# A change to a kernel

A Trainium2 kernel in raw Bass. Each change is traced through the code before it is run; then its result is given, and at the end why.

## The inputs

From the reference program:

~~~python
kernel_name = 'mk_seq_postln_d2_jaxref_r8_7d7fcf'
~~~

The reference program's inputs, by name, type and shape:

~~~text
L0_attn_x: float32 [8, 256, 128]
L0_attn_Wq: float32 [128, 128]
L0_attn_bq: float32 [128]
L0_attn_Wk: float32 [128, 128]
L0_attn_bk: float32 [128]
L0_attn_Wv: float32 [128, 128]
L0_attn_bv: float32 [128]
L0_attn_Wo: float32 [128, 128]
L0_attn_bo: float32 [128]
L0_ffn_Ws: float32 [128, 8]
L0_ffn_bs: float32 [8]
L0_ffn_W1: float32 [8, 128, 512]
L0_ffn_b1: float32 [8, 512]
L0_ffn_W2: float32 [8, 512, 128]
L0_ffn_b2: float32 [8, 128]
L1_attn_Wq: float32 [128, 128]
L1_attn_bq: float32 [128]
L1_attn_Wl: float32 [128, 32]
L1_attn_bl: float32 [32]
L1_attn_Wk: float32 [32, 128]
L1_attn_bk: float32 [128]
L1_attn_Wv: float32 [32, 128]
L1_attn_bv: float32 [128]
L1_attn_Wo: float32 [128, 128]
L1_attn_bo: float32 [128]
L1_ffn_keys: float32 [16, 128]
L1_ffn_w1: float32 [16, 512, 128]
L1_ffn_b1: float32 [16, 512]
L1_ffn_w2: float32 [16, 128, 512]
L1_ffn_b2: float32 [16, 128]
L1_ffn_rw: float32 [16, 128]
L1_ffn_rb: float32 [16]
~~~

## The kernel

This version passes the check below. Parts that the changes do not touch are left out, as marked.

~~~python
from contextlib import ExitStack
import numpy as np
import concourse.bass as bass
from concourse import mybir
F32 = mybir.dt.float32
F16 = mybir.dt.float16
BF16 = mybir.dt.bfloat16
I32 = mybir.dt.int32
ALU = mybir.AluOpType
ACT = mybir.ActivationFunctionType
AX = mybir.AxisListType
P = 128
TOK = 2048
NT = TOK // P
L = 256
NB = TOK // L
H = 16
HD = 8
HP = 32
NJ = H // 4
NROW = 3 * HD
# ... lines 22 to 24 left out
E0, E1 = 8, 16
# ... lines 26 to 29 left out
LAT = 32
# ... lines 31 to 38 left out
AHEAD = 3
NBITS = 30
# ... lines 41 to 43 left out
def program(nc, d):
    ctx = ExitStack()
    with ctx:
        def sb(name, shape, dt=F32):
            return ctx.enter_context(nc.sbuf_tensor(name, shape, dt))
        def sem(name):
            return ctx.enter_context(nc.semaphore(name))
        ident = sb("ident", [P, P])
        ident_h = sb("ident_h", [P, P], F16)
        tri = sb("tri", [P, P], BF16)
        ones_b = sb("ones_b", [P, P], BF16)
        ones = sb("ones", [P, P])
        bits = sb("bits", [P, NBITS // 2 * 3 * E0], I32)
        ropec = sb("ropec", [P, 2, HD])
        ropes = sb("ropes", [P, 2, HD])
        wqkv0 = sb("wqkv0", [P, 3 * P])
        braw = sb("braw", [3, 4 * P])
# ... lines 61 to 63 left out
        wo = [sb("wo0", [P, P]), sb("wo1", [P, P])]
        bo = [sb("bo0", [P, P]), sb("bo1", [P, P])]
        XB = sb("XB", [P, NT, P])
        wq1 = sb("wq1", [P, P])
        wl1 = sb("wl1", [P, LAT])
        bl1 = sb("bl1", [LAT, 1])
        wkv1 = sb("wkv1", [LAT + 1, 2 * P])
        ws0 = sb("ws0", [P, E0])
        bs0 = sb("bs0", [P, E0])
        keysT = sb("keysT", [P, E1])
        rwT = sb("rwT", [P, E1])
        rb = sb("rb", [P, E1])
        wr1 = sb("wr1", [P, E1])
        ksq = sb("ksq", [P, E1])
        br1 = sb("br1", [P, E1])
        b2 = [sb("b2_0", [E0, P]), sb("b2_1", [E1, P])]
        X = sb("X", [P, NT, P])
        XT = sb("XT", [P, TOK])
        Y = sb("Y", [P, NT, P])
# ... lines 83 to 86 left out
        xr = sb("xr", [P, 2, L])
        latT = sb("latT", [LAT + 1, L])
        qk = sb("qk", [P, 2, 2 * P])
        vraw = [sb(f"vraw{i}", [P, 2, P]) for i in range(2)]
        rt1 = sb("rt1", [P, 2, 2 * P])
        rt2 = sb("rt2", [P, 2, 2 * P])
        aug = [sb(f"aug{i}", [P, 2, 2 * H, HP], F16) for i in range(2)]
# ... lines 94 to 135 left out
        triX = sb("triX", [P, P + 1], BF16)
        triC = sb("triC", [P, P + 1], BF16)
        same_e = sb("same_e", [P, P], BF16)
        before = sb("before", [P, P], BF16)
# ... lines 140 to 149 left out
        selz = sb("selz", [P, 1 + E1 * NT], BF16)
# ... lines 151 to 164 left out
        tok = sb("tok", [P, 2, 1])
# ... lines 166 to 170 left out
        bank = [ctx.enter_context(nc.psum_tensor(f"bank{i}", [P, 512], F32)) for i in range(8)]
        half = [b[:, :].bitcast(F16) for b in bank]
# ... lines 173 to 178 stand in the diff
        lat_done = sem("lat_done")
        lat_ready = sem("lat_ready")
        proj_done = sem("proj_done")
        qkv_ready = sem("qkv_ready")
        rope_step = sem("rope_step")
        split_step = sem("split_step")
        aug_ready = sem("aug_ready")
        vaug_ready = sem("vaug_ready")
# ... lines 187 to 197 left out
        tq2_done = sem("tq2_done")
# ... lines 199 to 201 left out
        av_done = sem("av_done")
# ... lines 203 to 217 left out
        wr_ready = sem("wr_ready")
# ... lines 219 to 240 left out
        indj_ready = sem("indj_ready")
        ej_done = sem("ej_done")
# ... lines 243 to 249 stand in the diff
        idx_ready = sem("idx_ready")
        wc_ready = sem("wc_ready")
# ... lines 252 to 256 left out
        h_done = sem("h_done")
        gelu_done = sem("gelu_done")
# ... lines 259 to 265 stand in the diff
        sums_d = [[d["sum00"], d["sum01"]], [d["sum10"], d["sum11"]]]
        def wait_for(engine, semaphore, value):
            if not (isinstance(value, int) and value <= 0):
                engine.wait_ge(semaphore, value)
        def slot_steps(lay, engine, step):
# ... lines 271 to 273 left out
            with engine.Fori(1, J // 4 - 1) as jh:
# ... lines 275 to 278 left out
        def tile_expert(engine, lay, table, at, s, regs):
            top = (E0, E1)[lay] - 1
            if isinstance(at, int):
                return engine.value_load(table[0:1, at:at + 1], min_val=0, max_val=top)
            if s == 0:
                engine.load(regs, table[0:1, bass.ds(at, 4)])
            return engine.snap(regs[s], min_val=0, max_val=top)
# ... lines 286 to 310 stand in the diff
                src3 = d[f"w2_{lay}"][bass.ds(e, 1), :, :].rearrange("a (t p) c -> p (a t) c", p=P)
                at = bass.ds(e, 1)
                sp.dma_start(W[:, at, 0:WB].rearrange("p a f -> p (a f)"), src1).then_inc(w_in, 16)
                sp.dma_start(W[:, at, WB:W2AT].rearrange("p a f -> p (a f)"), src2).then_inc(w_in, 16)
# ... lines 315 to 330 stand in the diff
                        expert_weights(lay, n * bh + e)
            def tokens_out(lay):
                E = (E0, E1)[lay]
                tiles = lambda ap: ap.rearrange("(t p) c -> p t c", p=P)
                sp.wait_ge(xn_ready, NT * (2 * lay + 1))
                sp.dma_start(tiles(xs[lay][0:TOK, 0:P]), X[:, :, :]).then_inc(xs_in[lay], 16)
                sp.wait_ge(gate_ready, lay + 1)
# ... lines 338 to 344 stand in the diff
            for lay in range(2):
                sp.dma_start(xs[lay][TOK:ROWS, :], zero[:, 0:P + (E0, E1)[lay]]).then_inc(scratch_in, 16)
                for par in range(2):
                    sp.dma_start(sums_d[lay][par].rearrange("(t p) c -> p t c", p=P),
                                 zero[:, 0:P].unsqueeze(1).to_broadcast([P, NT + 1, P])).then_inc(scratch_in, 16)
            tokens_out(0)
            sp.wait_ge(xt_ready, 8)
# ... lines 352 to 354 left out
            sp.wait_ge(xn_ready, 4 * NT)
            sp.dma_start(out_v, X[:, :, :]).then_inc(out_done, 16)
            sp.wait_ge(out_done, 16)
        @block.gpsimd
        def _(pool):
            nc.gpsimd.memset(ones[:, :], 1.0)
            nc.gpsimd.memset(zero[:, :], 0.0)
            nc.gpsimd.memset(ones_b[:, :], 1.0)
            for i in range(2):
                nc.gpsimd.memset(aug[i][:, :, 0:H, NROW:HP], 0.0)
                nc.gpsimd.memset(aug[i][:, :, H:2 * H, NROW + 2:HP], 0.0)
                nc.gpsimd.memset(aug[i][:, :, H:2 * H, NROW:NROW + 2], MUNIT)
                nc.gpsimd.memset(vaug[i][:, :, :, HD + 1:HP], 0.0)
                nc.gpsimd.memset(KB[i][:, :, :, :].bitcast(I32), 0)
# ... lines 369 to 422 stand in the diff
                    pool.wait_ge(av_done, 4 * (g - 1))
                v = vraw[par][:, :, :].rearrange("p t (h x) -> p t h x", x=HD)
                one = ones[:, 0:HD].unsqueeze(1).unsqueeze(1).to_broadcast([P, 2, H, HD])
                nc.gpsimd.tensor_tensor(vaug[par][:, :, :, 0:HD], v, one, ALU.mult).then_inc(vaug_ready, 1)
# ... lines 427 to 435 stand in the diff
                if not (is_tile(lay, j - 1) or is_tile(lay, j + AHEAD)):
                    return
# ... lines 438 to 443 left out
                nc.gpsimd.tensor_tensor(hold[:, s:s + 1], ones[:, 0:1], ones[:, 0:1], ALU.mult).then_inc(held, 1)
                if is_tile(lay, j - 1):
                    nc.gpsimd.indirect_dma_start(sums_d[lay][(s - 1) % 2],
                                                 bass.IndirectOffsetOnAxis(idx_s[:, (s - 1) % 4:(s - 1) % 4 + 1], 0),
                                                 yo[:, (s - 1) % 4, :], None,
                                                 compute_op=ALU.add).then_inc(scattered[(s - 1) % 2], 16)
                if is_tile(lay, j + AHEAD):
                    q = (s + AHEAD) % 4
# ... lines 452 to 470 stand in the diff
                    i = 2 * ih
                    pool_iteration(lay, i, 0)
# ... lines 473 to 475 left out
                if lay == 1:
                    pool.wait_ge(xn_ready, 3 * NT)
                    nc.gpsimd.tensor_tensor(xsq[:, :, :], X[:, :, :], X[:, :, :], ALU.mult).then_inc(xsq_ready, 1)
# ... lines 479 to 482 left out
        def _(pe):
            def s1(lay, i, par, u):
# ... lines 485 to 491 left out
                if not (isinstance(i, int) and g == 0 and u < 2):
# ... lines 493 to 523 left out
            def bt(lay, b, pair):
                g = b + NB * lay
                pe.wait_ge(ot_ready, 2 * g + pair + 1)
                for t in range(2):
                    for jj in range(2):
                        at = P * (2 * t + jj)
                        last = nc.tensor.transpose(bank[M7][:, at:at + P], OT[:, pair, jj, P * t:P * t + P], ident[:, :])
                last.then_inc(bt_done, 1)
            def pe_iteration(lay, i, par, mx_on, soft_on, front_on, tail_on):
                g = i + NB * lay
                nxt = 1 - par
                for u in range(16):
# ... lines 536 to 539 left out
                    if u == 1 and soft_on:
                        pe.wait_ge(m_ready, g)
                        for j in range(NJ):
# ... lines 543 to 545 left out
                            if j % 2:
                                last.then_inc(tq2_done, 1)
# ... lines 548 to 560 left out
                    if u == 6 and tail_on:
                        pe.wait_ge(on_ready, 2 * (g - 2) + 2)
                        for t in range(2):
                            last = nc.tensor.transpose(bank[M7][:, P * t:P * t + P], on[:, t, :, :], ident[:, :])
                        last.then_inc(ox_done, 1)
                    if u == 9 and tail_on:
                        pe.wait_ge(ox_ready, g - 1)
                        for t in range(2):
                            last = nc.tensor.matmul(bank[M7][:, P * t:P * t + P], oxT[:, P * t:P * t + P], wo[lay][:, :],
# ... lines 570 to 579 left out
                    if u == 14 and soft_on:
                        if tail_on:
                            pe.wait_ge(y_ready, g - 1)
# ... lines 583 to 588 stand in the diff
                elif not (isinstance(b, int) and g == 0):
                    pe.wait_ge(tq_ready, g - 1)
                    if not (isinstance(b, int) and b <= 2):
# ... lines 592 to 611 stand in the diff
                                            start=False, stop=True)
                else:
                    nc.tensor.matmul(bank[M5][:, 0:P], tok, wq1[:, :], start=True, stop=False)
                    nc.tensor.matmul(bank[M5][:, 0:P], ones_b[0:3, :], bsplit[:, 3 * P:4 * P], start=False, stop=True)
                    last = nc.tensor.matmul(bank[M5][:, P:3 * P], latT[:, P * t:P * t + P], wkv1[:, :],
                                            start=True, stop=True)
                last.then_inc(proj_done, 1)
            def query_transposes(lay, b, par):
                g = b + NB * lay
                pe.wait_ge(aug_ready, g + 1)
                if not (isinstance(b, int) and b == NB - 1):
                    pe.wait_ge(qkv_ready, 2 * g + 4)
                for j in range(NJ):
                    for t in range(2):
                        last = nc.tensor.transpose(half[M5][:, L * j + P * t:L * j + P * t + P],
                                                   aug[par][:, t, 4 * j:4 * j + 4, :], ident_h[:, :])
                last.then_inc(tq_done, 1)
            def key_transposes(lay, b, par):
                g = b + NB * lay
                if not (isinstance(b, int) and b == 0):
                    pe.wait_ge(kb_act, 2 * g)
                    pe.wait_ge(kb_dve, 2 * g)
                for j in range(NJ):
                    for t in range(2):
                        last = nc.tensor.transpose(half[M6][:, L * j + P * t:L * j + P * t + P],
                                                   aug[par][:, t, H + 4 * j:H + 4 * j + 4, :], ident_h[:, :])
# ... lines 638 to 644 left out
            def logits(lay, w, E):
                pe.wait_ge(xt_ready, 8 * lay + 4)
                if lay == 1:
                    pe.wait_ge(wr_ready, 2)
# ... lines 649 to 666 left out
            def slot_table(lay):
# ... lines 668 to 676 left out
                nc.tensor.matmul(bank[6][:, 0:K], same_e[:, :], nrow[:, 0:K], start=True, stop=True).then_inc(ne_done, 1)
                pe.wait_ge(pad_ready, lay + 1)
                for k in range(K):
                    at = slice(8 + k, 9 + k)
# ... lines 681 to 685 left out
                    at = slice(16 + k, 17 + k)
# ... lines 687 to 697 left out
            def pe_slots(lay, j, s):
# ... lines 699 to 725 left out
                if is_tile(lay, j + 1):
                    q = (s + 1) % 4
# ... lines 728 to 735 stand in the diff
                if lay == 1:
                    pe.wait_ge(xt_ready, 8)
# ... lines 738 to 742 left out
                    front_latent(lay, 1, 1)
                front_proj(lay, 1, 1, 0)
# ... lines 745 to 750 stand in the diff
                    i = 2 * ih
                    pe_iteration(lay, i, 0, True, True, True, True)
# ... lines 753 to 758 left out
                if lay == 0:
                    logits(0, ws0, E0)
                    with pe.Fori(0, NBITS // 2) as it:
                        pe.wait_ge(cnt_ready, it + 1)
                        nc.tensor.matmul(bank[6][:, 0:3 * E0], ones_b[:, :], cnt[:, :], start=True,
                                         stop=True).then_inc(count_done, 1)
                    pe.wait_ge(cnt_ready, NBITS // 2 + 1)
                    nc.tensor.matmul(bank[6][:, 0:E0], ones_b[:, :], cnt[:, 0:E0], start=True,
                                     stop=True).then_inc(count_done, 1)
                    pe.wait_ge(tie_ready, 1)
                    nc.tensor.matmul(bank[7][:, 0:NT * E0], tri[:, :], eqb[:, :, :], start=True, stop=False)
                    nc.tensor.matmul(bank[7][:, 0:NT * E0], ones_b[:, :], cumb[:, :, :], start=False,
                                     stop=True).then_inc(rank_done, 1)
                else:
                    logits(1, wr1, E1)
                slot_table(lay)
                pe.wait_ge(w_in, 48 * (E0 + E1 * lay))
                slot_steps(lay, pe, lambda j, s: pe_slots(lay, j, s))
                gate_bias(lay, (E0, E1)[lay])
# ... lines 778 to 780 left out
        def _(act):
            def act_iteration(lay, i, par, mx_on, soft_on, front_on, tail_on):
                g = i + NB * lay
                nxt = 1 - par
                for u in range(16):
                    if u == 1 and soft_on:
                        for part in range(2):
                            act.wait_ge(tq2_done, 2 * g)
                            if part == 0 and not (isinstance(i, int) and g == 1):
                                act.wait_ge(st_done, 16 * (g - 1))
                            at = slice(2 * part, 2 * part + 2)
# ... lines 792 to 810 left out
                    if u == 7 and tail_on:
                        act.wait_ge(ox_done, g - 1)
                        nc.scalar.copy(oxT[:, :], bank[M7][:, 0:L]).then_inc(ox_ready, 1)
# ... lines 814 to 825 left out
            def lat_evac(b):
# ... lines 827 to 829 left out
                nc.scalar.activation(latT[0:LAT, :], bank[M5][0:LAT, 0:L], ACT.Identity,
                                     bias=bl1[:, 0:1]).then_inc(lat_ready, 1)
# ... lines 832 to 842 left out
            def front_evac(lay, b, par, t):
                g = b + NB * lay
                if t == 0 and lay == 0 and not (isinstance(b, int) and g == 0):
                    act.wait_ge(rope_step, 7 * g - 1)
                if t == 0 and lay == 1:
                    act.wait_ge(aug_ready, g - 1)
# ... lines 849 to 851 left out
                nc.scalar.copy(qk_of(lay, par)[:, t, :], bank[M5][:, 0:2 * P])
                nc.scalar.copy(vraw[par][:, t, :], bank[M5][:, 2 * P:3 * P]).then_inc(qkv_ready, 1)
# ... lines 854 to 856 left out
            def turn_evac(n):
                for c in range(0, 4, 2):
                    act.wait_ge(xt_done, 4 * n + c + 1)
                    nc.scalar.copy(XT[:, CH * c:CH * c + CH], bank[c][:, :]).then_inc(xt_ready, 1)
# ... lines 861 to 865 left out
            def act_slots(lay, j, s):
# ... lines 867 to 877 left out
                    wait_for(act, h_done, kd)
                    nc.scalar.copy(xsT[:, (s + 1) % 2, :], bank[(s + 1) % 2][:, 0:P]).then_inc(xsT_ready, 1)
# ... lines 880 to 889 stand in the diff
                if lay == 1:
                    lat_evac(1)
# ... lines 892 to 897 left out
                with act.Fori(1, NB // 2 - 1) as ih:
# ... lines 899 to 908 left out
                E = (E0, E1)[lay]
                nc.scalar.activation(pr[:, :, 0:E], lg[:, :, 0:E], ACT.Exp).then_inc(lexp_ready, 1)
                act.wait_ge(w_in, 48 * (E0 + E1 * lay))
# ... lines 912 to 918 left out
        def _(dve):
            steps = [0]
            def step(ins):
                steps[0] += 1
                ins.then_inc(rstep, 1)
                dve.wait_ge(rstep, steps[0])
            def dve_iteration(lay, i, par, mx_on, soft_on, front_on, tail_on):
                g = i + NB * lay
                nxt = 1 - par
                for u in range(16):
# ... lines 929 to 936 left out
                    if u == 10 and tail_on:
                        dve.wait_ge(pj_done, g - 1)
                        at = bass.ds(2 * (i - 2), 2)
                        nc.vector.tensor_tensor(Y[:, at, :], bank[M7][:, 0:2 * P].rearrange("p (t c) -> p t c", t=2),
                                                XB[:, at, :], ALU.add).then_inc(y_ready, 1)
# ... lines 942 to 947 left out
                if mx_on:
                    dve.wait_ge(s1_used, 16 * g + 16)
                    nc.vector.tensor_scalar(mneg[:, :, :], mx[:, :, :], -1.0 / MUNIT, None, ALU.mult).then_inc(m_step, 1)
                    dve.wait_ge(m_step, 2 * g + 1)
                    nc.vector.tensor_copy(aug[par][:, :, 0:H, NROW], mneg[:, :, :]).then_inc(m_step, 1)
                    dve.wait_ge(m_step, 2 * g + 2)
                    nc.vector.tensor_tensor(aug[par][:, :, 0:H, NROW + 1], mneg[:, :, :], aug[par][:, :, 0:H, NROW],
                                            ALU.subtract).then_inc(m_ready, 1)
# ... lines 956 to 968 left out
            def q_evac(lay, b, par):
# ... lines 970 to 973 left out
                nc.vector.tensor_copy(QT[par][:, :, :], half[M5]).then_inc(tq_ready, 1)
            def norm(lay, b, pair):
# ... lines 976 to 978 left out
                nc.vector.reciprocal(rden[:, pair, :], o[:, :, HD]).then_inc(rden_ready, 1)
# ... lines 980 to 987 left out
            def layernorm(n, src):
# ... lines 989 to 996 left out
                nc.vector.tensor_scalar(mv[:, :, 1], mv[:, :, 1], EPS, None, ALU.add).then_inc(var_ready, 1)
# ... lines 998 to 1001 left out
                for t in range(NT):
                    nc.vector.tensor_scalar(X[:, t, :], src[:, t, :], rstd[:, t:t + 1], nmr[:, t:t + 1], ALU.mult,
                                            ALU.add).then_inc(xn_ready, 1)
            def turn_evac(n):
                for c in range(1, 4, 2):
                    dve.wait_ge(xt_done, 4 * n + c + 1)
                    nc.vector.tensor_copy(XT[:, CH * c:CH * c + CH], bank[c][:, :]).then_inc(xt_ready, 1)
            def bc(ap, E):
                return ap.unsqueeze(2).to_broadcast([P, NT, E])
            def select_first_layer():
# ... lines 1012 to 1018 left out
                nc.vector.tensor_tensor(lgv, lgv, bc(col[:, :], E), ALU.subtract).then_inc(lsh_ready, 1)
# ... lines 1020 to 1027 left out
                with dve.Fori(0, NBITS // 2 // 3) as it:
                    for u in range(3):
# ... lines 1030 to 1040 left out
                        with nc.allow_low_precision(reason="counts up to 16"):
                            nc.vector.tensor_reduce(cnt[:, :], by_e(cmp_[:, :, :]), AX.X, ALU.add).then_inc(cnt_ready, 1)
                        dve.wait_ge(count_done, 3 * it + u + 1)
                        nc.vector.scalar_tensor_tensor(out=keep[:, :], in0=bank[6][:, 0:C], scalar=float(CAP),
                                                       in1=cand[:, :], op0=ALU.is_ge, op1=ALU.mult).then_inc(rstep, 1)
# ... lines 1046 to 1055 left out
                with nc.allow_low_precision(reason="counts up to 16"):
                    nc.vector.tensor_reduce(cnt[:, 0:E], by_e(gtm[:, :, 0:E]), AX.X, ALU.add).then_inc(cnt_ready, 1)
# ... lines 1058 to 1077 left out
                nc.vector.tensor_tensor(gv, gtm[:, :, 0:E], prv, ALU.mult).then_inc(gate_ready, 1)
            def select_second_layer():
# ... lines 1080 to 1090 left out
                nc.vector.tensor_tensor(lg[:, :, :], cum[0][:, :, :], bc(top8[:, :, 0], E),
                                        ALU.subtract).then_inc(lsh_ready, 1)
# ... lines 1093 to 1113 left out
                nc.vector.tensor_tensor(gate[:, :, :], gtm[:, :, :], bc(col2[:, :], E), ALU.mult).then_inc(gate_ready, 1)
            def sums(lay):
                dve.wait_ge(xs_in[lay], 32)
                for c in range(4):
                    dve.wait_ge(gb_done, 4 * lay + c + 1)
                    nc.vector.tensor_tensor(X[:, 4 * c:4 * c + 4, :], bank[c][:, :].rearrange("p (t c) -> p t c", c=P),
                                            X[:, 4 * c:4 * c + 4, :], ALU.add).then_inc(biased, 1)
# ... lines 1121 to 1146 left out
            def dve_slots(lay, j, s):
                kd = j + NJT[0] * lay
                E = (E0, E1)[lay]
# ... lines 1150 to 1156 left out
                if is_tile(lay, j + AHEAD):
                    q, at = (s + AHEAD) % 2, bass.ds(j + AHEAD, 1)
                    k2 = 2 * (kd + AHEAD)
                    dve.wait_ge(list_done, kd + AHEAD + 1)
                    nc.vector.tensor_scalar(hit[:, q, :], bank[6 + q][:, 0:P], slot_at[:, at], bank[6 + q][:, P:P + 1],
                                            ALU.is_le, ALU.add, accum_out=tok[:, q, :]).then_inc(lstep, 1)
                    dve.wait_ge(lstep, k2 + 1)
                    nc.vector.scalar_tensor_tensor(out=tpad[:, q, :], in0=tok[:, q, :], scalar=float(DUMMY),
                                                   in1=pcol[:, :], op0=ALU.is_ge, op1=ALU.mult).then_inc(lstep, 1)
                    dve.wait_ge(lstep, k2 + 2)
                    nc.vector.tensor_tensor(idx_all[:, at], tok[:, q, :], tpad[:, q, :], ALU.add)
                    nc.vector.tensor_tensor(idx_g[:, (s + AHEAD) % 4:(s + AHEAD) % 4 + 1], tok[:, q, :], tpad[:, q, :],
                                            ALU.add).then_inc(idx_ready, 1)
                if is_tile(lay, j - 1):
# ... lines 1171 to 1173 left out
                    nc.vector.tensor_copy(idx_s[:, (s - 1) % 4:(s - 1) % 4 + 1], idx_all[:, bass.ds(j - 1, 1)])
                    dve.wait_ge(eo_done, kd)
                    nc.vector.tensor_scalar(yo[:, (s - 1) % 4, :], bank[4 + q][:, 0:P], xg[:, (s - 1) % 4, bass.ds(e + P, 1)], None,
# ... lines 1177 to 1189 stand in the diff
            bias_next(nc.vector.tensor_copy(bpart[0][:, :], braw[:, :]), 1)
            bias_next(nc.vector.tensor_tensor(brest[:, :], braw[:, :], bpart[0][:, :], ALU.subtract), 2)
            bias_next(nc.vector.tensor_copy(bpart[1][:, :], brest[:, :]), 3)
            bias_next(nc.vector.tensor_tensor(bpart[2][:, :], brest[:, :], bpart[1][:, :], ALU.subtract), 4)
            bias_next(nc.vector.tensor_scalar(brest[:, :], bpart[0][:, :], ident[0:3, 0:1], None, ALU.mult), 5)
            for r in range(1, 3):
                out = bsplit if r == 2 else brest
# ... lines 1197 to 1202 stand in the diff
                dve.wait_ge(xb_ready, lay + 1)
                dve_iteration(lay, 0, 0, True, False, True, False)
                dve_iteration(lay, 1, 1, True, True, True, False)
                with dve.Fori(1, NB // 2 - 1) as ih:
# ... lines 1207 to 1209 left out
                dve_iteration(lay, NB - 2, 0, True, True, True, True)
                dve_iteration(lay, NB - 1, 1, True, True, False, True)
# ... lines 1212 to 1217 stand in the diff
                    select_first_layer()
                else:
                    dve.wait_ge(ksq_done, 1)
                    step(nc.vector.tensor_tensor(br1[:, :], rb[:, :], bank[6][:, 0:E1], ALU.subtract))
                    select_second_layer()
# ... lines 1223 to 1231 stand in the diff
def shape_constants():
    inv = (np.float32(1.0) / np.float32(10000.0) ** (np.arange(0, HD, 2, dtype=np.float32) / np.float32(HD))).astype(np.float32)
    ang = np.arange(L, dtype=np.float32)[:, None] * inv[None, :]
    cos, sin = np.cos(ang).astype(np.float32), np.sin(ang).astype(np.float32)
    lay = lambda a: np.ascontiguousarray(a.reshape(2, P, HD).transpose(1, 0, 2))
# ... lines 1237 to 1239 left out
    rows = np.arange(E1 * NT)
    first = (rows % NT == 0) & (rows > 0)
    return {
        "c_ident": np.eye(P, dtype=np.float32),
        "c_ident_h": np.eye(P, dtype=np.float16),
# ... lines 1245 to 1250 left out
        "c_bits": np.tile(np.repeat(bit, E0)[None, :], (P, 1)),
        "c_ropec": lay(np.concatenate([cos, cos], 1)),
        "c_ropes": lay(np.concatenate([-sin, sin], 1)),
    }
def kernel(**inputs):
# ... lines 1256 to 1259 left out
    x = a["L0_attn_x"].reshape(TOK, P)
# ... lines 1261 to 1283 left out
    zero, one = np.zeros((P, 1)), np.ones((P, 1))
# ... lines 1285 to 1296 left out
    for lay, E in ((0, E0), (1, E1)):
        d[f"xs{lay}"] = nc.dram_tensor(f"xs{lay}", (ROWS, P + E), F32, kind="Internal").ap()
        for par in range(2):
# ... lines 1300 to 1304 left out
~~~

## The check

Each version is built for the chip and then run in the instruction-level simulator with its race detector on. The run must end, and the outputs must be finite and agree with the reference within bounds. A version can fail by a data race, a semaphore race, a deadlock, NaN or inf, wrong values, a read of memory that it has not written, or a refusal by the build. The simulator fills memory that was never written with NaN and refuses most reads of bytes that still belong to an earlier tile. The race detector takes semaphore waits and drains, with what follows from them, as order. Queue order serves between TensorE's matmuls and transposes, except in the row-tile case below; on another engine it does not order a compute instruction's write after an earlier compute instruction's read, whatever the distance. It also counts as data races, when nothing orders them, two engines on one PSUM bank and 32-partition quadrant, reads included; two matmuls from different row tiles of one tiling mode into one bank and quadrant; and two Pool instructions in which different Q7 cores both read or both write the same 16 partitions, the cores being counted from each operand's start partition. A wait on an engine's compute instruction covers its earlier compute instructions. Most reads of SBUF or PSUM bytes last written under another tensor's name are refused, padding included.

## Change 1, to the kernel above

~~~diff
--- before.py
+++ after.py
@@ -173,6 +173,7 @@
         S1B, STB, OTB, M5, M6, M7 = (0, 1), (2, 3), 4, 5, 6, 7
         consts_in = sem("consts_in")
         weights_in = sem("weights_in")
+        first_in = sem("first_in")
         x_in = sem("x_in")
         zeroed = sem("zeroed")
         xr_ready = [sem("xr_ready0"), sem("xr_ready1")]
@@ -243,7 +244,7 @@
         ej_ready = sem("ej_ready")
         scratch_in = sem("scratch_in")
         xs_in = [sem("xs_in0"), sem("xs_in1")]
-        back_in = sem("back_in")
+        back_in = [sem("back_in0"), sem("back_in1")]
         ind_ready = sem("ind_ready")
         list_done = sem("list_done")
         lstep = sem("lstep")
@@ -259,7 +260,7 @@
         eo_done = sem("eo_done")
         yo_ready = sem("yo_ready")
         out_done = sem("out_done")
-        N_CONST, N_WEIGHT = 20, 17
+        N_FIRST, N_CONST, N_WEIGHT = 7, 16, 15
         def qk_of(lay, par):
             return (qk, rt1)[par] if lay == 1 else qk
         xs = [d["xs0"], d["xs1"]]
@@ -286,25 +287,76 @@
         def is_tile(lay, j):
             return not isinstance(j, int) or 0 <= j < NJT[lay]
         block = ctx.enter_context(nc.Block())
+        v4 = lambda t: t[:, :, :].rearrange("p t (h x) -> p t h x", x=HD)
+        def rope(engine, lay, b, par):
+            g = b + NB * lay
+            engine.wait_ge(qkv_ready, 2 * g + 2)
+            n = 2 * P // HD
+            cos = ropec[:, :, :].unsqueeze(2).to_broadcast([P, 2, n, HD])
+            sin = ropes[:, :, :].unsqueeze(2).to_broadcast([P, 2, n, HD])
+            hh = HD // 2
+            if not isinstance(b, int) or b > 0:
+                engine.wait_ge(aug_ready, g)
+            for t in range(2):
+                engine.tensor_tensor(v4(rt1)[:, t], v4(qk)[:, t], cos[:, t], ALU.mult).then_inc(rope_step, 1)
+                engine.tensor_tensor(v4(rt2)[:, t, :, 0:hh], v4(qk)[:, t, :, hh:HD], sin[:, t, :, 0:hh],
+                                        ALU.mult).then_inc(rope_step, 1)
+                engine.tensor_tensor(v4(rt2)[:, t, :, hh:HD], v4(qk)[:, t, :, 0:hh], sin[:, t, :, hh:HD],
+                                        ALU.mult).then_inc(rope_step, 1)
+            engine.wait_ge(rope_step, 7 * g + 6)
+            engine.tensor_tensor(rt1[:, :, :], rt1[:, :, :], rt2[:, :, :], ALU.add).then_inc(rope_step, 1)
+        def build_aug(engine, lay, b, par):
+            g = b + NB * lay
+            if isinstance(b, int) and b == 1:
+                engine.wait_ge(aug_ready, g)
+            if lay == 0:
+                engine.wait_ge(rope_step, 7 * g + 7)
+            else:
+                engine.wait_ge(qkv_ready, 2 * g + 2)
+            if not (isinstance(b, int) and g < 2):
+                engine.wait_ge(tq2_done, 2 * (g - 1))
+            A = aug[par]
+            s4 = v4(qk_of(lay, par) if lay == 1 else rt1)
+            one = ones[:, 0:HD].unsqueeze(1).unsqueeze(1).to_broadcast([P, H, 2, HD])
+            for t in range(2):
+                qin = s4[:, t, 0:H, :].unsqueeze(2).to_broadcast([P, H, 2, HD])
+                kin = s4[:, t, H:2 * H, :].unsqueeze(2).to_broadcast([P, H, 2, HD])
+                qout = A[:, t, 0:H, 0:2 * HD].rearrange("p h (r x) -> p h r x", x=HD)
+                kout = A[:, t, H:2 * H, 0:4 * HD].rearrange("p h (r y) -> p h r y", r=2)[:, :, :, 0:HD]
+                if t == 0:
+                    engine.tensor_tensor(qout, qin, one, ALU.mult).then_inc(split_step, 1)
+                else:
+                    engine.tensor_scalar(qout, qin, 1.0, None, ALU.mult).then_inc(split_step, 1)
+                engine.tensor_scalar(kout, kin, 1.0, None, ALU.mult).then_inc(split_step, 1)
+            engine.memset(A[:, :, 0:H, NROW:NROW + 2], 0.0)
+            engine.wait_ge(split_step, 4 * g + 4)
+            for t in range(2):
+                engine.tensor_tensor(A[:, t, 0:H, 2 * HD:3 * HD], s4[:, t, 0:H, :], A[:, t, 0:H, 0:HD],
+                                        ALU.subtract)
+                last = engine.tensor_tensor(A[:, t, H:2 * H, HD:2 * HD], s4[:, t, H:2 * H, :],
+                                               A[:, t, H:2 * H, 0:HD], ALU.subtract)
+            last.then_inc(aug_ready, 1)
         @block.sync
         def _(sp):
-            for n, dst in (("ident", ident), ("ident_h", ident_h), ("tri", tri), ("ropec", ropec),
-                           ("ropes", ropes), ("bits", bits), ("triX", triX), ("triC", triC), ("same_e", same_e),
+            sp.dma_start(XT[:, 0:2 * L], d["xT"][:, 0:2 * L]).then_inc(first_in, 16)
+            for n, dst in (("wqkv0", wqkv0), ("braw", braw), ("c_ident", ident), ("c_ropec", ropec),
+                           ("c_ropes", ropes), ("c_ident_h", ident_h)):
+                sp.dma_start(dst[:], d[n]).then_inc(first_in, 16)
+            sp.dma_start(X[:, :, :], d["x"].rearrange("(t p) c -> p t c", p=P)).then_inc(x_in, 16)
+            sp.dma_start(XT[:, 2 * L:TOK], d["xT"][:, 2 * L:TOK]).then_inc(x_in, 16)
+            for lay in range(2):
+                sp.dma_start(bo[lay][:, :], d[f"bo{lay}"].to_broadcast([P, P])).then_inc(weights_in, 16)
+                sp.dma_start(wo[lay][:, :], d[f"wo{lay}"]).then_inc(weights_in, 16)
+            for dst, src in ((wq1, "wq1"), (wl1, "wl1"), (bl1, "bl1"), (wkv1, "wkv1"), (ws0, "ws0"),
+                             (keysT, "keysT"), (rwT, "rwT"), (b2[0], "b2_0"), (b2[1], "b2_1")):
+                sp.dma_start(dst[:], d[src]).then_inc(weights_in, 16)
+            sp.dma_start(bs0[:, :], d["bs0"].to_broadcast([P, E0])).then_inc(weights_in, 16)
+            sp.dma_start(rb[:, :], d["rb"].to_broadcast([P, E1])).then_inc(weights_in, 16)
+            for n, dst in (("tri", tri), ("bits", bits), ("triX", triX), ("triC", triC), ("same_e", same_e),
                            ("before", before), ("pad_before", pad_before), ("first_row", first_row),
                            ("shift", shift), ("cross", cross), ("dtok", dtok), ("dexp", dexp), ("slot_in", slot_in),
                            ("tile_at", tile_at), ("slot_at", slot_at), ("pcol", pcol)):
                 sp.dma_start(dst[:], d["c_" + n]).then_inc(consts_in, 16)
-            sp.dma_start(XT[:, :], d["xT"]).then_inc(x_in, 16)
-            sp.dma_start(X[:, :, :], d["x"].rearrange("(t p) c -> p t c", p=P)).then_inc(x_in, 16)
-            for dst, src in ((wqkv0, "wqkv0"), (braw, "braw"), (wo[0], "wo0"), (wo[1], "wo1"),
-                             (wq1, "wq1"), (wl1, "wl1"), (bl1, "bl1"),
-                             (wkv1, "wkv1"), (ws0, "ws0"), (keysT, "keysT"), (rwT, "rwT"),
-                             (b2[0], "b2_0"), (b2[1], "b2_1")):
-                sp.dma_start(dst[:], d[src]).then_inc(weights_in, 16)
-            for lay in range(2):
-                sp.dma_start(bo[lay][:, :], d[f"bo{lay}"].to_broadcast([P, P])).then_inc(weights_in, 16)
-            sp.dma_start(bs0[:, :], d["bs0"].to_broadcast([P, E0])).then_inc(weights_in, 16)
-            sp.dma_start(rb[:, :], d["rb"].to_broadcast([P, E1])).then_inc(weights_in, 16)
             def expert_weights(lay, e):
                 src1 = d[f"w1_{lay}"][bass.ds(e, 1), :, :].rearrange("a p f -> p (a f)")
                 src2 = d[f"b1_{lay}"][bass.ds(e, 1), :, :].rearrange("a p f -> p (a f)")
@@ -315,16 +367,18 @@
                 sp.dma_start(W[:, at, W2AT:WROW].rearrange("p a (t c) -> p (a t) c", c=P), src3).then_inc(w_in, 16)
             def batch_in(lay, b, slot):
                 g = b + NB * lay
-                if not (isinstance(b, int) and g < 2):
+                if not (isinstance(b, int) and g < 4):
                     sp.wait_ge(proj_done, 2 * (g - 1))
                 sp.dma_start(xr[:, slot, :], XT[:, bass.ds(b * L, L)]).then_inc(xr_ready[slot], 16)
             def batches_in(lay):
                 n = (E0, E1)[lay] // (NB // 2)
-                batch_in(lay, 0, 0)
-                batch_in(lay, 1, 1)
+                for s in range(2):
+                    batch_in(lay, 2 + s, s)
                 for e in range(n):
                     expert_weights(lay, e)
-                with sp.Fori(1, NB // 2) as bh:
+                for e in range(n, 2 * n):
+                    expert_weights(lay, e)
+                with sp.Fori(2, NB // 2) as bh:
                     batch_in(lay, 2 * bh, 0)
                     batch_in(lay, 2 * bh + 1, 1)
                     for e in range(n):
@@ -338,7 +392,7 @@
                 sp.dma_start(tiles(xs[lay][0:TOK, P:P + E]), gate[:, :, 0:E]).then_inc(xs_in[lay], 16)
                 for par, dst in ((0, Y), (1, XB)):
                     sp.wait_ge(scattered[par], 8 * (NJT[lay] + lay * NJT[0]))
-                    sp.dma_start(dst[:, :, :], tiles(sums_d[lay][par][0:TOK, :])).then_inc(back_in, 16)
+                    sp.dma_start(dst[:, :, :], tiles(sums_d[lay][par][0:TOK, :])).then_inc(back_in[par], 16)
             sp.wait_ge(x_in, 32)
             batches_in(0)
             sp.wait_ge(zeroed, 2)
@@ -369,54 +423,6 @@
                 last = nc.gpsimd.memset(vaug[i][:, :, :, HD:HD + 1], 1.0)
             last.then_inc(zeroed, 1)
             pool.wait_ge(zeroed, 2)
-            v4 = lambda t: t[:, :, :].rearrange("p t (h x) -> p t h x", x=HD)
-            def rope(lay, b, par):
-                g = b + NB * lay
-                pool.wait_ge(qkv_ready, 2 * g + 2)
-                if True:
-                    n = 2 * P // HD
-                    cos = ropec[:, :, :].unsqueeze(2).to_broadcast([P, 2, n, HD])
-                    sin = ropes[:, :, :].unsqueeze(2).to_broadcast([P, 2, n, HD])
-                    hh = HD // 2
-                    if not isinstance(b, int) or b > 0:
-                        pool.wait_ge(aug_ready, g)
-                    for t in range(2):
-                        nc.gpsimd.tensor_tensor(v4(rt1)[:, t], v4(qk)[:, t], cos[:, t], ALU.mult).then_inc(rope_step, 1)
-                        nc.gpsimd.tensor_tensor(v4(rt2)[:, t, :, 0:hh], v4(qk)[:, t, :, hh:HD], sin[:, t, :, 0:hh],
-                                                ALU.mult).then_inc(rope_step, 1)
-                        nc.gpsimd.tensor_tensor(v4(rt2)[:, t, :, hh:HD], v4(qk)[:, t, :, 0:hh], sin[:, t, :, hh:HD],
-                                                ALU.mult).then_inc(rope_step, 1)
-                    pool.wait_ge(rope_step, 7 * g + 6)
-                    nc.gpsimd.tensor_tensor(rt1[:, :, :], rt1[:, :, :], rt2[:, :, :], ALU.add).then_inc(rope_step, 1)
-            def build_aug(lay, b, par):
-                g = b + NB * lay
-                if lay == 0:
-                    pool.wait_ge(rope_step, 7 * g + 7)
-                else:
-                    pool.wait_ge(qkv_ready, 2 * g + 2)
-                if not (isinstance(b, int) and g < 2):
-                    pool.wait_ge(tq2_done, 2 * (g - 1))
-                A = aug[par]
-                s4 = v4(qk_of(lay, par) if lay == 1 else rt1)
-                one = ones[:, 0:HD].unsqueeze(1).unsqueeze(1).to_broadcast([P, H, 2, HD])
-                for t in range(2):
-                    qin = s4[:, t, 0:H, :].unsqueeze(2).to_broadcast([P, H, 2, HD])
-                    kin = s4[:, t, H:2 * H, :].unsqueeze(2).to_broadcast([P, H, 2, HD])
-                    qout = A[:, t, 0:H, 0:2 * HD].rearrange("p h (r x) -> p h r x", x=HD)
-                    kout = A[:, t, H:2 * H, 0:4 * HD].rearrange("p h (r y) -> p h r y", r=2)[:, :, :, 0:HD]
-                    if t == 0:
-                        nc.gpsimd.tensor_tensor(qout, qin, one, ALU.mult).then_inc(split_step, 1)
-                    else:
-                        nc.gpsimd.tensor_scalar(qout, qin, 1.0, None, ALU.mult).then_inc(split_step, 1)
-                    nc.gpsimd.tensor_scalar(kout, kin, 1.0, None, ALU.mult).then_inc(split_step, 1)
-                nc.gpsimd.memset(A[:, :, 0:H, NROW:NROW + 2], 0.0)
-                pool.wait_ge(split_step, 4 * g + 4)
-                for t in range(2):
-                    nc.gpsimd.tensor_tensor(A[:, t, 0:H, 2 * HD:3 * HD], s4[:, t, 0:H, :], A[:, t, 0:H, 0:HD],
-                                            ALU.subtract)
-                    last = nc.gpsimd.tensor_tensor(A[:, t, H:2 * H, HD:2 * HD], s4[:, t, H:2 * H, :],
-                                                   A[:, t, H:2 * H, 0:HD], ALU.subtract)
-                last.then_inc(aug_ready, 1)
             def build_vaug(lay, b, par):
                 g = b + NB * lay
                 if not (isinstance(b, int) and g < 2):
@@ -427,9 +433,9 @@
             def pool_iteration(lay, i, par):
                 build_vaug(lay, i, par)
                 if not (isinstance(i, int) and i > NB - 2):
-                    build_aug(lay, i + 1, 1 - par)
+                    build_aug(pool, lay, i + 1, 1 - par)
                 if lay == 0 and not (isinstance(i, int) and i > NB - 3):
-                    rope(lay, i + 2, par)
+                    rope(pool, lay, i + 2, par)
             def pool_slots(lay, j, s):
                 kd = j + NJT[0] * lay
                 E = (E0, E1)[lay]
@@ -452,19 +458,16 @@
                     nc.gpsimd.indirect_dma_start(xg[:, q, 0:P + E], None, xs[lay],
                                                  bass.IndirectOffsetOnAxis(idx_g[:, q:q + 1], 0)
                                                  ).then_inc(gathered[q], 16)
-            pool.wait_ge(consts_in, 16 * N_CONST)
-            pool.wait_ge(x_in, 32)
-            pool.wait_ge(weights_in, 16 * N_WEIGHT)
+            pool.wait_ge(first_in, 16 * N_FIRST)
             for lay in range(2):
+                if lay == 0:
+                    rope(pool, lay, 1, 1)
+                    pool.wait_ge(x_in, 32)
+                    pool.wait_ge(weights_in, 16 * N_WEIGHT)
                 if lay == 1:
                     pool.wait_ge(xn_ready, 2 * NT)
                 nc.gpsimd.tensor_tensor(XB[:, :, :], X[:, :, :], bo[lay][:, :].unsqueeze(1).to_broadcast([P, NT, P]),
                                         ALU.add).then_inc(xb_ready, 1)
-                if lay == 0:
-                    rope(lay, 0, 0)
-                build_aug(lay, 0, 0)
-                if lay == 0:
-                    rope(lay, 1, 1)
                 pool_iteration(lay, 0, 0)
                 pool_iteration(lay, 1, 1)
                 with pool.Fori(1, NB // 2 - 1) as ih:
@@ -583,6 +586,13 @@
                         bt(lay, i - 1, 0)
                     if u in (14, 15) and soft_on:
                         av(lay, i - 1, nxt, 2, u - 14)
+            def stream(b, par, at, n):
+                if isinstance(b, int) and b < 2:
+                    return XT[:, b * L + at:b * L + at + n]
+                return xr[:, par, at:at + n]
+            def xr_wait(lay, b, par):
+                if not (isinstance(b, int) and b < 2):
+                    pe.wait_ge(xr_ready[par], 8 * (b - par) + 8 * (NB - 2) * lay)
             def m5_read(b, g):
                 if isinstance(b, int) and b == 1:
                     pe.wait_ge(qkv_ready, 2 * g)
@@ -592,20 +602,20 @@
                         pe.wait_ge(tq2_ready, 2 * (g - 2))
             def front_latent(lay, b, par):
                 g = b + NB * lay
-                pe.wait_ge(xr_ready[par], 8 * (g - par) + 16)
+                xr_wait(lay, b, par)
                 m5_read(b, g)
-                nc.tensor.matmul(bank[M5][0:LAT, 0:L], wl1[:, :], xr[:, par, :], start=True,
+                nc.tensor.matmul(bank[M5][0:LAT, 0:L], wl1[:, :], stream(b, par, 0, L), start=True,
                                  stop=True).then_inc(lat_done, 1)
             def front_proj(lay, b, par, t):
                 g = b + NB * lay
                 if lay == 1 and t == 0:
                     pe.wait_ge(lat_ready, b + 1)
                 if lay == 0 and t == 0:
-                    pe.wait_ge(xr_ready[par], 8 * (g - par) + 16)
+                    xr_wait(lay, b, par)
                     m5_read(b, g)
                 if t == 1:
                     pe.wait_ge(qkv_ready, 2 * g + 1)
-                tok = xr[:, par, P * t:P * t + P]
+                tok = stream(b, par, P * t, P)
                 if lay == 0:
                     nc.tensor.matmul(bank[M5][:, 0:3 * P], tok, wqkv0[:, :], start=True, stop=False)
                     last = nc.tensor.matmul(bank[M5][:, 0:3 * P], ones_b[0:3, :], bsplit[:, 0:3 * P],
@@ -728,8 +738,7 @@
                     pe.wait_ge(gathered[q], 4 * (kd + 1 - q) + 16)
                     wait_for(pe, xsT_ready, kd)
                     nc.tensor.transpose(bank[(s + 1) % 2][:, 0:P], xg[:, q, 0:P], ident[:, :]).then_inc(tp_done, 1)
-            pe.wait_ge(consts_in, 16 * N_CONST)
-            pe.wait_ge(weights_in, 16 * N_WEIGHT)
+            pe.wait_ge(first_in, 16 * N_FIRST)
             pe.wait_ge(zeroed, 2)
             pe.wait_ge(bias_step, 7)
             for lay in range(2):
@@ -745,6 +754,9 @@
                 front_proj(lay, 1, 1, 1)
                 query_transposes(lay, 0, 0)
                 key_transposes(lay, 0, 0)
+                if lay == 0:
+                    pe.wait_ge(weights_in, 16 * N_WEIGHT)
+                    pe.wait_ge(consts_in, 16 * N_CONST)
                 pe_iteration(lay, 0, 0, True, False, True, False)
                 pe_iteration(lay, 1, 1, True, True, True, False)
                 with pe.Fori(1, NB // 2 - 1) as ih:
@@ -880,10 +892,10 @@
                 if is_tile(lay, j + 2):
                     e = tile_expert(act, lay, ej_in, j + 4, s, act_experts)
                     nc.scalar.copy(wc[:, (s + 2) % 4, :], W[:, bass.ds(e, 1), 0:W2AT]).then_inc(wc_ready, 1)
-            act.wait_ge(weights_in, 16 * N_WEIGHT)
             act.wait_ge(zeroed, 2)
             for lay in range(2):
                 if lay == 1:
+                    act.wait_ge(weights_in, 16 * N_WEIGHT)
                     lat_evac(0)
                 front_evac(lay, 0, 0, 0)
                 front_evac(lay, 0, 0, 1)
@@ -1177,13 +1189,8 @@
                                             ALU.mult).then_inc(yo_ready, 1)
             nc.vector.memset(selz[:, 0:1], 0.0)
             nc.vector.memset(latT[LAT:LAT + 1, :], 1.0).then_inc(zeroed, 1)
-            dve.wait_ge(weights_in, 16 * N_WEIGHT)
-            dve.wait_ge(consts_in, 16 * N_CONST)
+            dve.wait_ge(first_in, 16 * N_FIRST)
             dve.wait_ge(zeroed, 2)
-            dve.wait_ge(x_in, 32)
-            nc.vector.tensor_tensor(ksq[:, :], keysT[:, :], keysT[:, :], ALU.mult).then_inc(wr_ready, 1)
-            nc.vector.scalar_tensor_tensor(out=wr1[:, :], in0=keysT[:, :], scalar=2.0, in1=rwT[:, :], op0=ALU.mult,
-                                           op1=ALU.add).then_inc(wr_ready, 1)
             def bias_next(ins, n):
                 ins.then_inc(bias_step, 1)
                 dve.wait_ge(bias_step, n)
@@ -1197,6 +1204,9 @@
                 bias_next(nc.vector.scalar_tensor_tensor(out=out[:, :], in0=bpart[r][:, :], scalar=ident[0:3, r:r + 1],
                                                          in1=brest[:, :], op0=ALU.mult, op1=ALU.add), 5 + r)
             for lay in range(2):
+                if lay == 0:
+                    rope(dve, lay, 0, 0)
+                build_aug(dve, lay, 0, 0)
                 q_evac(lay, 0, 0)
                 keys_evac(lay, 0, 0, 0)
                 keys_evac(lay, 0, 0, 1)
@@ -1212,6 +1222,13 @@
                 dve_iteration(lay, NB, 0, False, True, False, True)
                 dve_iteration(lay, NB + 1, 1, False, False, False, True)
                 dve.wait_ge(y_ready, NB * (lay + 1))
+                if lay == 0:
+                    dve.wait_ge(weights_in, 16 * N_WEIGHT)
+                    dve.wait_ge(consts_in, 16 * N_CONST)
+                else:
+                    nc.vector.tensor_tensor(ksq[:, :], keysT[:, :], keysT[:, :], ALU.mult).then_inc(wr_ready, 1)
+                    nc.vector.scalar_tensor_tensor(out=wr1[:, :], in0=keysT[:, :], scalar=2.0, in1=rwT[:, :],
+                                                   op0=ALU.mult, op1=ALU.add).then_inc(wr_ready, 1)
                 layernorm(2 * lay, Y)
                 turn_evac(2 * lay)
                 if lay == 0:
@@ -1223,9 +1240,10 @@
                 slot_table(lay)
                 slot_steps(lay, dve, lambda j, s: dve_slots(lay, j, s))
                 sums(lay)
-                dve.wait_ge(back_in, 32 * (lay + 1))
-                step(nc.vector.tensor_tensor(Y[:, :, :], Y[:, :, :], XB[:, :, :], ALU.add))
-                step(nc.vector.tensor_tensor(Y[:, :, :], Y[:, :, :], X[:, :, :], ALU.add))
+                dve.wait_ge(back_in[0], 16 * (lay + 1))
+                step(nc.vector.tensor_tensor(X[:, :, :], X[:, :, :], Y[:, :, :], ALU.add))
+                dve.wait_ge(back_in[1], 16 * (lay + 1))
+                step(nc.vector.tensor_tensor(Y[:, :, :], X[:, :, :], XB[:, :, :], ALU.add))
                 layernorm(2 * lay + 1, Y)
                 if lay == 0:
                     turn_evac(1)
~~~

### Trace

1. The diff, in order.
   - Semaphores: `first_in` is added, `back_in` becomes a pair, and the totals become 7, 16 and 15.
   - `rope` and `build_aug` leave Pool's block and take an `engine` (buffers `rt1`, `rt2`, `aug`, `qk`; semaphores `rope_step`, `split_step`, `aug_ready`). `build_aug` gains a wait at b=1.
   - SP: loads are reordered and `XT` is split at column 512. `batch_in` covers only b>=2, and experts are issued in new places.
   - Pool: starts on `first_in`. Rope 0 and both layers' first aug builds leave it.
   - PE: batches 0 and 1 stream from `XT` (`stream`, `xr_wait`). The weight and constant waits move later.
   - ACT: the weight wait moves to layer 1.
   - DVE: takes rope 0 and the first aug build. `ksq` and `wr1` move to layer 1, and the final sum goes through `X`.

2. Load counts. `first_in` gets XT plus six others = 7, wait 112. Weights: 4 from the bo/wo loop, 9 from the list, `bs0` and `rb` = 15, wait 240. Constants: tri, bits, triX, triC, same_e, before, pad_before, first_row, shift, cross, dtok, dexp, slot_in, tile_at, slot_at, pcol = 16, wait 256. `x_in`: X and the rest of XT = 32. SP issues all of them before its first wait, so none can block another. Each wait is the full total, which the Trainium skill (DMA page) requires before data counts as landed.

3. Does an early reader touch a late load? PE's first products use `XT[:, 0:512]`, `wqkv0` and `bsplit`, and its transposes use `ident_h`; all come from `first_in` or `bias_step`. `wo` comes after the PE's weight wait. DVE's bias chain reads `braw` and `ident`, and its rope reads `ropec` and `ropes`. Pool reads `bo` and `X` after both of its waits. ACT's `bl1` is read in `lat_evac`, behind the layer 1 weight wait. DVE reads `XB` behind `xb_ready`. Some iteration bodies are left out and cannot be checked; the printed readers are covered.

4. `xr` counts, NB=8. Each slot gets three loads a layer. Slot 0, layer 0: b=2,4,6 give 16,32,48, and `8 * (b - par)` asks 16,32,48. Slot 1: b=3 asks 8*2=16, b=7 asks 48. Layer 1 adds 8*6=48, so b=2 asks 64. The counts match.

5. Can a reload overwrite a batch in use? b=4 waits `proj_done` 6, so batch 2 is projected. b=7 waits 12, so batch 5 is projected. In layer 1, b=2 has g=10 and waits 18; slot 0's last reader was g=6, and g=8 reads `XT`. That wait cannot hang, because g=8 needs no `xr`. g=11 waits 20, reached by g=9, also read from `XT`. Layer 0's b=2,3 fill fresh slots after `x_in`.

6. Experts, E=8: n=2, so 0,1 then 2,3 then bh=2: 4,5 and bh=3: 6,7. E=16: 0..7, then 8..11, 12..15. The totals of 48 per expert still hold.

7. `XT` read directly. Layer 1's PE waits `xt_ready` 8, the count after turns 0 and 1. Later evacuations into `XT` wait `xt_done`, issued after the PE's own projections. The tail of the XT load is ordered by `x_in` through SP, `xr_ready` and PE.

8. Startup across engines, layer 0. ACT evacuates batch 0, `qkv_ready`=2. DVE's rope makes 6 increments, waits 6, adds, reaches 7. `build_aug` waits 7, makes four splits, waits `split_step` 4, finishes with `aug_ready`=1. ACT's batch 1 evacuation waits 7*1-1=6, so `qk` is free. Pool's rope 1 waits `qkv_ready` 4 and `aug_ready` 1, then makes steps 8 to 13 and waits 13. Could Pool's increments meet DVE's wait for 6? No, `aug_ready` 1 precedes them, and it covers DVE's reads of `rt1` and `rt2`. PE's `query_transposes` needs 1 and 4, both reachable. DVE then waits `xb_ready`, which Pool gives after rope 1. No cycle.

9. Handover of `split_step`. Pool's g=1 build has b==1, waits `aug_ready` 1, then targets 8. A middle one, g=4, is Pool alone and targets 20. In layer 1, DVE's g=8 waits `qkv_ready` 18 and `tq2_done` 14, the last use of `aug[0]` at g=6, then `split_step` 36. Pool's g=9 waits `aug_ready` 9 first. ACT's write of `rt1` for g=9 waits `aug_ready` 8, after Pool's g=7 read. ACT's g=10 write of `qk` waits 9, after DVE's read. All ordered.

10. Legality on DVE. Patterns have at most three free dimensions, within the 3-D form; operands are in SBUF and start at partition 0, so no quadrant mismatch arises. The fp16 outputs are elementwise, not reductions. The memset of columns 24:26 follows Pool's fill through `zeroed` 2, and `mneg` copies come after `s1_used`.

11. `ksq` and `wr1`. Their only printed need is layer 1: `pe.wait_ge(wr_ready, 2)`. DVE waited for weights in layer 0, and both increments come before the layer 1 selection. `ksq_done` therefore still has its producer.

12. The final sum. `back_in[0]` gets 16 a layer and `back_in[1]` 16, matching 16*(lay+1). The first step now reads `X` directly after `sums(lay)`, whose last printed write is `X[:, 4 * c:4 * c + 4, :]` with `.then_inc(biased, 1)`. Before, a `step` on Y and XB stood between and its `rstep` wait covered that write. Does `back_in[0]` cover it? It follows `scattered`, not `biased`. The Trainium skill (VectorE page) says queue order does not make this read after write safe. A wait on `biased` could stand in lines 1121 on, which are left out. `biased` exists with a per-chunk count, but its waiter is not printed. This remains open.

13. The rest of that sum: the first `step` waits before the second reads `X`, and the second waits before `layernorm` rewrites `X`. `XB` is read behind `back_in[1]`. Pool's next rewrite of `XB` after layer 0's sum is at `xn_ready` 32. The changed addition order moves only rounding.

14. Weighing. The printed counts, handovers and buffer reuse close. The riskiest new access is the read of `X` right after `sums`; an unprinted `biased` wait would close it, and the printed lines do not prove a race. Were it to fail, a data race would be the first report. The expectation is a pass, with that reservation.

Verdict before the run: it passes the check (chance of passing: 74 in 100).

### Result

The version failed with a data race.

~~~text
RaceCondition: Single-core race (core 0)
WRITE(vraw0) without proper synchronization with prior op READ(vraw0) which is Pool instruction #195, but this WRITE is only synchronized with Pool instructions through #183.
Prior Instruction I-779 :  PL TensorTensor wait:S[av_done]>=28 out=[dt.float32@vaug0_set:[[1024, 128], [32, 32], [1, 8]]] in=[dt.float32@vraw0_set:[[256, 128], [1, 256]], dt.float32@ones_set:[[128, 128], [0, 2], [0, 16], [1, 8]]] op=AluOpType.mult  update:S[vaug_ready]++1
Current Instruction I-5968 : ACT TensorCopy out=[dt.float32@vraw0_set:[[256, 128], [1, 128]]] in=[dt.float32@bank5_set+256:[[512, 128], [1, 128]]]  update:S[qkv_ready]++1
~~~

## Trying a fix

The Pool read's wait, `av_done`>=28, is `4 * (g - 1)` at g=8: `build_vaug(1, 0, 0)`. The ACT write, on `vraw0`, t=0, is likely batch 8's own `front_evac`, so Pool read before the data arrived. `build_vaug` has no `qkv_ready` wait. Removing Pool's `build_aug(lay, 0, 0)` removed the wait for 18 in front of it. Layer 0 keeps `rope(pool, lay, 1, 1)`, and later batches have their aug build first. The repair must order the read after ACT's second copy; a wait inside `build_vaug` guards every batch where the read stands. The same slip is at the final sum: `X` is now read without the earlier `step` wait that covered the writes of `sums`, so a wait for four `biased` per layer goes there.

~~~diff
--- before.py
+++ after.py
@@ -428,4 +428,5 @@
                 if not (isinstance(b, int) and g < 2):
                     pool.wait_ge(av_done, 4 * (g - 1))
+                pool.wait_ge(qkv_ready, 2 * g + 2)
                 v = vraw[par][:, :, :].rearrange("p t (h x) -> p t h x", x=HD)
                 one = ones[:, 0:HD].unsqueeze(1).unsqueeze(1).to_broadcast([P, 2, H, HD])
@@ -1241,4 +1242,5 @@
                 slot_steps(lay, dve, lambda j, s: dve_slots(lay, j, s))
                 sums(lay)
+                dve.wait_ge(biased, 4 * (lay + 1))
                 dve.wait_ge(back_in[0], 16 * (lay + 1))
                 step(nc.vector.tensor_tensor(X[:, :, :], X[:, :, :], Y[:, :, :], ALU.add))
~~~

At g=8 Pool now waits for `qkv_ready` 18, as it did before the change, so the read follows both ACT copies. Other batches already met their count, so no new cycle arises. `biased` reaches 4 and 8 from DVE's own earlier instructions and cannot hang. The reuse of `vraw0` at g=10 rests on left-out waits that the change did not touch. A second hidden fault in left-out readers is the main risk, and a pass is likely. Chance of passing: 82 in 100.

The patched version passed the check.

The run confirms the repair, on the simulator and not on a chip. The `qkv_ready` wait cures the fault and keeps the build on DVE. It stands ahead of Pool's read, so it could not order a later batch's copy after that read; the pass bears out that the reported write was batch 8's own. It repeats a wait already met at every batch but layer 1's batch 0. The `biased` hunk was not tested alone: whether it was needed rests on left-out lines, so calling that read "the same slip" was a guess, and the hunk may add order that already stood.

## Why change 1 failed

The deciding rule is the check's: a read and a write of the same bytes by two engines need an order that follows from waits or drains, and here the read had to come after the write. The Trainium skill (architecture page) calls unsynchronised access to one memory a real hazard; a chip could build `vaug0` from batch 6's values. A chip was not run. Before the change, `build_aug`'s layer 1 wait stood ahead of `build_vaug` on Pool and protected its read too.

The trace in hindsight. No step visited `build_vaug`. Step 1 noted that both layers' first aug builds leave Pool, but did not list the waits leaving with them. Step 9 followed `aug`, `rt1` and `qk` through layer 1's handover and ended "All ordered". It quoted the `qkv_ready` 18 wait as DVE's and never asked which later Pool instruction had relied on it. Step 14's "The printed counts, handovers and buffer reuse close" was therefore false, and the read of `X` was not the riskiest new access.

The printed code showed it. `pool_iteration` begins with `build_vaug(lay, i, par)`, and between `pool.wait_ge(xn_ready, 2 * NT)` and that call stands just the `XB` addition. Step 8 checked layer 0, where Pool's rope 1 waits `qkv_ready` 4; layer 1 has no such rope.

Step 12's doubt about `X` after `sums` was not this fault. The patched version adds a `biased` wait there, so its pass does not show whether the left-out lines already ordered that read.

To carry over. When a block moves to another engine, list each wait it held and look, in every layer, for later instructions on the old engine whose reads or writes relied on that wait and have no other order. Here `qkv_ready` covered `vraw` as well as `qk`.
